# A change to a kernel

A Trainium2 kernel in raw Bass for eight cores. Each change is traced through the code before it is run; then its result is given, and at the end why.

## The inputs

From the reference program:

~~~python
kernel_name = 'mk_seq_preln_d1_jaxref_2048_d084f5'
def setup_inputs(seed: int = 0):
    np.random.seed(seed)
    _w = jnp.asarray
    def _L0_attn_setup():
        import jax, jax.numpy as jnp
        import numpy as np
        N_KV_HEAD = 8
        GROUP_SIZE = 4
        ROPE_BASE = 10000.0
        def _rope(x):
            t, d = (x.shape[-2], x.shape[-1])
            j = jnp.arange(d // 2, dtype=jnp.float32)
            theta = jnp.asarray(ROPE_BASE, jnp.float32) ** (-2.0 * j / d)
            pos = (jnp.arange(t, dtype=jnp.float32) + 1.0)[:, None]
            ang = pos * theta[None, :]
            C = jnp.concatenate([ang, ang], axis=-1)
            x2 = jnp.concatenate([-x[..., d // 2:], x[..., :d // 2]], axis=-1)
            return x * jnp.cos(C) + x2 * jnp.sin(C)
        key = jax.random.key(seed)
        ks = jax.random.split(key, 9)
        b, t, e = (2, 2048, 2048)
        kv = e // GROUP_SIZE
        s_in = 1.0 / np.sqrt(e)
        return {'x': jax.random.normal(ks[0], (b, t, e), jnp.float32), 'Wq': jax.random.normal(ks[1], (e, e), jnp.float32) * s_in, 'bq': jax.random.normal(ks[2], (e,), jnp.float32) * 0.01, 'Wk': jax.random.normal(ks[3], (kv, e), jnp.float32) * s_in, 'bk': jax.random.normal(ks[4], (kv,), jnp.float32) * 0.01, 'Wv': jax.random.normal(ks[5], (kv, e), jnp.float32) * s_in, 'bv': jax.random.normal(ks[6], (kv,), jnp.float32) * 0.01, 'Wo': jax.random.normal(ks[7], (e, e), jnp.float32) * s_in, 'bo': jax.random.normal(ks[8], (e,), jnp.float32) * 0.01}
    _L0_attn_in = _L0_attn_setup()
    def _L0_ffn_setup():
        import jax, jax.numpy as jnp
        import numpy as np
        D_HIDDEN = 2048
        D_EXPERT = 1408
        N_EXPERTS = 8
        TOP_K = 2
        N_SHARED = 2
        D_SHARED = D_EXPERT * N_SHARED
        key = jax.random.key(seed)
        ks = jax.random.split(key, 8)
        s = 0.02
        return {'x': jax.random.normal(ks[0], (4, 2048, D_HIDDEN), dtype=jnp.float32), 'W_g': jax.random.normal(ks[1], (D_HIDDEN, N_EXPERTS), dtype=jnp.float32) * s, 'Wg': jax.random.normal(ks[2], (N_EXPERTS, D_HIDDEN, D_EXPERT), dtype=jnp.float32) * s, 'Wu': jax.random.normal(ks[3], (N_EXPERTS, D_HIDDEN, D_EXPERT), dtype=jnp.float32) * s, 'Wd': jax.random.normal(ks[4], (N_EXPERTS, D_EXPERT, D_HIDDEN), dtype=jnp.float32) * s, 'Ws_gate': jax.random.normal(ks[5], (D_HIDDEN, D_SHARED), dtype=jnp.float32) * s, 'Ws_up': jax.random.normal(ks[6], (D_HIDDEN, D_SHARED), dtype=jnp.float32) * s, 'Ws_down': jax.random.normal(ks[7], (D_SHARED, D_HIDDEN), dtype=jnp.float32) * s}
    _L0_ffn_in = _L0_ffn_setup()
    _d = {
        "L0_attn_x": _L0_attn_in["x"],
        "L0_attn_Wq": _L0_attn_in["Wq"],
        "L0_attn_bq": _L0_attn_in["bq"],
        "L0_attn_Wk": _L0_attn_in["Wk"],
        "L0_attn_bk": _L0_attn_in["bk"],
        "L0_attn_Wv": _L0_attn_in["Wv"],
        "L0_attn_bv": _L0_attn_in["bv"],
        "L0_attn_Wo": _L0_attn_in["Wo"],
        "L0_attn_bo": _L0_attn_in["bo"],
        "L0_ffn_W_g": _L0_ffn_in["W_g"],
        "L0_ffn_Wg": _L0_ffn_in["Wg"],
        "L0_ffn_Wu": _L0_ffn_in["Wu"],
        "L0_ffn_Wd": _L0_ffn_in["Wd"],
        "L0_ffn_Ws_gate": _L0_ffn_in["Ws_gate"],
        "L0_ffn_Ws_up": _L0_ffn_in["Ws_up"],
        "L0_ffn_Ws_down": _L0_ffn_in["Ws_down"],
    }
    _x0 = _d["L0_attn_x"]
    _d["L0_attn_x"] = jax.random.normal(jax.random.fold_in(jax.random.key(seed), 1), (4, 2048, 2048), dtype=_x0.dtype)
    del _x0
    return _d
~~~

## The kernel

This version passes the check below. Parts that the changes do not touch are left out, as marked.

~~~python
import numpy as np
import ml_dtypes
import concourse.bass as bass
import concourse.mybir as mybir
from concourse.bass_utils import run_bass_kernel_spmd
F32 = mybir.dt.float32
BF16 = mybir.dt.bfloat16
I32 = mybir.dt.int32
AF = mybir.ActivationFunctionType
OP = mybir.AluOpType
AX = mybir.AxisListType
B, T, E = 4, 2048, 2048
H, G, D = 8, 4, 64
NQ = 1024
NEXP = 8
HID = 1408
NCH = 11
FT = 16
EPS = 1e-5
NEG = -30000.0
S0 = 384
SD = 256
ND = 6
OV0 = NEXP * S0
NSLOT = OV0 + ND * SD
# ... lines 26 to 32 stand in the diff
    def view(self, off, p0, p1, cols, dtype):
        return self.h[p0:p1, off:off + cols * mybir.dt.size(dtype)].bitcast(dtype)
def share(n, parts, k):
    return range(n * k // parts, n * (k + 1) // parts)
def build_program():
    nc = bass.Bass("TRN2", target_bir_lowering=False)
    pe, dve, act, pool, sp = nc.tensor, nc.vector, nc.scalar, nc.gpsimd, nc.sync
    def inp(name, shape, dt=F32):
        return nc.dram_tensor(name, shape, dt, kind="ExternalInput")
    dx = inp("x_tm", [T, E]).ap()
    dWk = inp("Wk_s", [4, 128, 2048]).ap()
    dWv = inp("Wv_s", [4, 128, 2048]).ap()
    dWq = inp("Wq_s", [4, 4, 128, 2048]).ap()
    dWo = inp("Wo_s", [4, 4, 128, 2048]).ap()
    hWg_r = inp("W_g", [E, NEXP])
    dSGU = inp("shared_gu", [2, NCH, 2, 128, E]).ap()
# ... lines 49 to 55 stand in the diff
    dmaskS = inp("maskS", [128, 256], BF16).ap()
    dmaskT = inp("maskT", [128, 512], BF16).ap()
    dconst = inp("consts", [128, 512]).ap()
    dout = nc.dram_tensor("out_tm", [NQ, E], F32, kind="ExternalOutput").ap()
    dx2 = nc.dram_tensor("x2s", [NQ, E], F32).ap()
    dxn2 = nc.dram_tensor("xn2s", [NQ, E], BF16).ap()
# ... lines 62 to 70 stand in the diff
        s = cm.__enter__()
        cms.append(cm)
        return s
    arena_cm = nc.sbuf_tensor("arena", [128, 207 * 1024], mybir.dt.uint8)
    M = Mem(arena_cm.__enter__())
    psum_cm = nc.psum_tensor("psum", [128, 4096], F32)
    psum = psum_cm.__enter__()
    def PS(bank, c0=0, c1=512, p0=0, p1=128):
        return psum[p0:p1, bank * 512 + c0:bank * 512 + c1]
    def PB(bank, c0=0, c1=1024, p0=0, p1=128):
        return psum[p0:p1, bank * 512 + c0 // 2:bank * 512 + c1 // 2].bitcast(BF16)
    O_K, O_V, R_Q, R_W, R_P, R_L = 6144, 38912, 55552, 88320, 153856, 186624
    I128b = M.view(0, 0, 128, 128, BF16)
# ... lines 84 to 101 left out
    lnv = [M.view(4416 + 4 * r, 0, 128, 1, F32) for r in range(4)]
    rstd = [M.view(4432 + 4 * r, 0, 128, 1, F32) for r in range(4)]
    mp = [M.view(4448 + 64 * r, 0, 128, 16, F32).rearrange("p (g c) -> p g c", c=4) for r in range(3)]
    mneg = [M.view(4640 + 16 * r, 0, 128, 4, F32) for r in range(2)]
    mparts = [M.view(4704 + 16 * r, 0, 128, 8, BF16).rearrange("p (g c) -> p g c", c=2) for r in range(2)]
    rz = [M.view(4736 + 16 * r, 0, 128, 4, F32) for r in range(2)]
    st2 = M.view(4768, 0, 128, 24, F32)
    mv2 = M.view(4864, 0, 128, 2, F32)
    lnv2 = M.view(4872, 0, 128, 1, F32)
    rstd2 = M.view(4876, 0, 128, 1, F32)
    w1 = M.view(4880, 0, 128, 8, F32)
    w2 = M.view(4912, 0, 128, 8, F32)
    slot1 = M.view(4944, 0, 128, 8, I32)
# ... lines 115 to 123 stand in the diff
    nc.const_aps.register(F32, 0.0, fc[:, 0:1])
    nc.const_aps.register(F32, EPS, fc[:, 1:2])
    def load_act_set(idx):
        act.add_instruction(mybir.InstLoadActFuncSet(
            name=nc.get_next_instruction_name(), act_func_set_id=idx, ins=[], outs=[]))
    nc.all_engine_barrier()
    x_in = [M.view(R_Q + 8192 * r, 0, 128, E, F32) for r in range(3)]
    xT_odd = [M.view(R_Q + 24576 + 4096 * r, 0, 128, E, BF16) for r in range(2)]
    Wk = M.view(R_W, 0, 128, 8192, BF16)
    Wv = M.view(R_W + 16384, 0, 128, 8192, BF16)
    xT_own = [M.view(R_W + 32768 + 4096 * p, 0, 128, E, BF16) for p in range(8)]
    Wq = [M.view(o, 0, 128, 8192, BF16) for o in (R_P, R_P + 16384, R_W, R_W + 16384)]
    xn = [M.view(R_L + 4096 * r, 0, 128, E, BF16) for r in range(2)]
    tab_own = M.view(R_L + 8192, 0, 128, 1024, F32)
    tab = [M.view(R_L + 12288 + 512 * r, 0, 128, 128, F32) for r in range(3)]
    t1 = M.view(R_L + 13824, 0, 128, 512, F32)
# ... lines 140 to 155 stand in the diff
    s_tabo = sem("own_tables_loaded")
    s_wk = [sem(f"wk_loaded{r}") for r in range(4)]
    s_wv = sem("wv_loaded")
    s_wq = [sem(f"wq_loaded{r}") for r in range(4)]
    s_mv = sem("moments_done")
    s_rstd = sem("rstd_done")
    s_xn = sem("x_normed")
    s_xt = sem("x_turned")
    s_xe = sem("x_turned_copied")
    s_k = sem("k_product_done")
    s_kf = sem("k_product_read")
    s_kr = sem("k_rotated")
    s_kt = sem("k_turned")
    s_ke = sem("k_turned_copied")
    s_v = sem("v_product_done")
    s_ve = sem("v_copied")
    s_q = sem("q_product_done")
    s_qf = sem("q_product_read")
# ... lines 174 to 194 stand in the diff
                sp.wait_ge(s_xn, t - 2)
                sp.dma_start(out=x_in[t % 3], in_=dx[t * 128:(t + 1) * 128, :]).then_inc(s_x[t % 3], 16)
# ... lines 197 to 227 stand in the diff
        for j in range(18):
            if j < 16:
                act.wait_ge(s_mv, j + 1)
                act.activation(out=lnv[j % 4], in_=mv[j % 4][:, 1:2], func=AF.Ln, bias=EPS)
                act.drain()
                act.activation(out=rstd[j % 4], in_=lnv[j % 4], func=AF.Exp, scale=-0.5).then_inc(s_rstd, 1)
            if 1 <= j < 17:
                t = j - 1
                act.wait_ge(s_xt, t + 1)
                if t % 2 == 1 and t >= 5:
                    act.wait_ge(s_v, t - 3)
                act.copy(out=xT(t), in_=psum[:, (t % 2) * 1024:(t % 2) * 1024 + 1024].bitcast(BF16)).then_inc(s_xe, 1)
            if j >= 2:
                t = j - 2
                act.wait_ge(s_v, t + 1)
                act.copy(out=va[:, t, :, 0:64], in_=PS(5).rearrange("p (h d) -> p h d", d=64)).then_inc(s_ve, 1)
                act.wait_ge(s_kt, t + 1)
                act.copy(out=kT[0:64, :, t * 128:(t + 1) * 128],
                         in_=PB(7, 0, 1024, 0, 64).rearrange("p (h t) -> p h t", t=128)).then_inc(s_ke, 1)
    def rope(ps, tb, out):
        p3 = ps.rearrange("p (h d) -> p h d", d=64)
        a3 = t1.rearrange("p (h d) -> p h d", d=64)
        b3 = t2.rearrange("p (h d) -> p h d", d=64)
        dve.tensor_tensor(out=a3, in0=p3, in1=tb[:, 0:64].unsqueeze(1).to_broadcast([128, 8, 64]), op=OP.mult)
        dve.tensor_tensor(out=b3[:, :, 0:32], in0=p3[:, :, 32:64],
                          in1=tb[:, 64:96].unsqueeze(1).to_broadcast([128, 8, 32]), op=OP.mult)
        return dve.tensor_tensor(out=b3[:, :, 32:64], in0=p3[:, :, 0:32],
# ... lines 255 to 260 stand in the diff
                dve.wait_ge(s_rstd, t + 1)
                if t >= 2:
                    dve.wait_ge(s_xt, t - 1)
                dve.tensor_scalar(out=xn[t % 2], in0=x_in[t % 3], scalar1=mv[t % 4][:, 0:1],
                                  scalar2=rstd[t % 4], op0=OP.subtract, op1=OP.mult).then_inc(s_xn, 1)
            if j < 16:
                dve.wait_ge(s_x[j % 3], 16 * (j // 3 + 1))
                for i in range(4):
# ... lines 269 to 279 stand in the diff
                dve.wait_ge(s_k, t + 1)
                rope(PS(4 + 2 * (t % 2)), tab[t % 3], kr).then_inc(s_kf, 1)
                dve.drain()
                if t >= 1:
                    dve.wait_ge(s_kt, t)
                dve.tensor_tensor(out=kr, in0=t1, in1=t2, op=OP.add).then_inc(s_kr, 1)
        dve.wait_ge(s_tabo, 16)
        for c in range(4):
            for p in range(8):
                n = c * 8 + p
                dve.wait_ge(s_q, n + 1)
                dve.drain()
# ... lines 292 to 295 left out
    def one_pe():
# ... lines 297 to 302 left out
                                 xn[t % 2][:, f * 128:(f + 1) * 128], I128b)
            m.then_inc(s_xt, 1)
        pe.wait_ge(s_const, 16)
        turn(0)
        for t in range(16):
            bank = 4 + 2 * (t % 2)
            pe.wait_ge(s_xe, t + 1)
            if t >= 2:
                pe.wait_ge(s_kf, t - 1)
            for f in range(FT):
                if t == 0 and f % 4 == 0:
                    pe.wait_ge(s_wk[f // 4], 16)
# ... lines 315 to 321 stand in the diff
            if t == 0:
                pe.wait_ge(s_wv, 64)
            else:
                pe.wait_ge(s_ve, t)
            for f in range(FT):
                pe.matmul(PS(5), xT(t)[:, f * 128:(f + 1) * 128], Wv[:, f * 512:(f + 1) * 512],
                          start=(f == 0), stop=False)
            pe.matmul(PS(5), ones128[0:2, :], brow[:, 512:1024], start=False, stop=True).then_inc(s_v, 1)
            pe.wait_ge(s_kr, t + 1)
            if t >= 1:
                pe.wait_ge(s_ke, t)
# ... lines 333 to 338 stand in the diff
                n = c * 8 + p
                if n >= 4:
                    pe.wait_ge(s_qf, n - 3)
                elif n == 0:
                    pe.wait_ge(s_xe, 16)
                for f in range(FT):
                    pe.matmul(PS(n % 4), xT_own[p][:, f * 128:(f + 1) * 128], Wq[c][:, f * 512:(f + 1) * 512],
                              start=(f == 0), stop=False)
                pe.matmul(PS(n % 4), ones128[0:2, :], brow[:, 1024 + c * 512:1536 + c * 512],
                          start=False, stop=True).then_inc(s_q, 1)
    one_sync()
    one_pool()
    one_act()
    one_dve()
    one_pe()
    Wo = [M.view(R_W + 16384 * c, 0, 128, 8192, BF16) for c in range(4)]
    PT = [M.view(R_P + 1024 * r, 0, 128, 512, BF16) for r in range(16)]
    y = [M.view(R_P + 16384 + 4096 * r, 0, 128, E, BF16) for r in range(2)]
    yT = M.view(R_P + 24576, 0, 128, E, BF16)
# ... lines 358 to 363 stand in the diff
    PAIR = [7 - s // 8 for s in range(NSTEP)]
    NT = [2 * (PAIR[s] + 1) for s in range(NSTEP)]
    NS = [2 if NT[s] == 2 else 4 * ((NT[s] + 3) // 4) for s in range(NSTEP)]
    TILE0, ITEM0 = [0], [0]
    for s in range(NSTEP):
        TILE0.append(TILE0[-1] + NT[s])
        ITEM0.append(ITEM0[-1] + NS[s])
    NTILE = TILE0[-1]
    LAG = 6
    P_YT, P_WO, P_XT, P_LG, P_END = (0, 11), (22, 42, 62, 82), (123, 134), 145, 161
    P_RSTD, P_NORM = 106, 110
    POST0 = [TILE0[8 * (j + 1)] + LAG + 1 for j in range(8)]
    def post_units(m):
        for j in range(7):
# ... lines 378 to 384 stand in the diff
    s_qt = sem("q_turned")
    s_qe = sem("q_turned_copied")
    s_S = sem("scores_done")
    s_red = sem("scores_reduced")
    s_mm = sem("max_split")
    s_mt = sem("max_turned")
    s_me = sem("max_rows_copied")
    s_ST = sem("turned_scores_done")
    s_exp = sem("exp_done")
    s_av = sem("value_tile_done")
    s_yn = sem("y_normed")
    s_YT = sem("y_half_turned")
    s_ye = sem("y_half_copied")
    s_WO = sem("o_strip_done")
    s_xo = sem("o_strip_added")
    s_xre = sem("x_reloaded")
    s_x2s = sem("x2_stored")
    s_mv2 = sem("x2_moments_done")
    s_rs2 = sem("x2_rstd_done")
    s_xn2 = sem("x2_normed")
    s_xns = sem("norm_stored")
    s_XT = sem("norm_half_turned")
    s_xte = sem("norm_half_copied")
    s_LG = sem("logits_done")
# ... lines 409 to 418 stand in the diff
            if j:
                sp.wait_ge(s_xo, 4 * j)
            sp.dma_start(out=x_re, in_=dx[2 * p * 128:(2 * p + 1) * 128, :]).then_inc(s_xre, 16)
            sp.wait_ge(s_xo, 4 * (j + 1))
            sp.dma_start(out=dx2[rows, :], in_=x2).then_inc(s_x2s, 16)
            sp.wait_ge(s_xn2, j + 1)
            sp.dma_start(out=dxn2[rows, :], in_=xn2).then_inc(s_xns, 16)
    def two_pool():
        pool.wait_ge(s_q, 32)
# ... lines 428 to 434 stand in the diff
            pe.wait_ge(s_qd, (h // 2) * 8 + p + 1)
            if s >= 1:
                pe.wait_ge(s_qe, s)
            if s >= 3:
                pe.wait_ge(s_me, s - 2)
            for g in range(G):
                m = pe.transpose(PB(6, g * 128, (g + 1) * 128, 0, 64),
                                 QX[:, 2 * h + g // 2, p, (g % 2) * 64:(g % 2) * 64 + 64], I128b)
            m.then_inc(s_qt, 1)
        def scores(s, i):
            h, n, nk = s % 8, ITEM0[s] + i, NT[s] * 128
            if i == 0:
# ... lines 447 to 494 left out
        def post(j, q):
            p = 7 - j
            for hf in range(2):
                f = q - P_YT[hf]
                if 0 <= f < 8:
# ... lines 500 to 503 left out
                    elif q == P_YT[1]:
                        pe.wait_ge(s_ye, 2 * j + 1)
                    m = pe.transpose(PB(7, f * 128, (f + 1) * 128),
                                     y[j % 2][:, (8 * hf + f) * 128:(8 * hf + f + 1) * 128], I128b)
                    if f == 7:
                        m.then_inc(s_YT, 1)
            for c in range(4):
                f = q - P_WO[c]
                if f == 0:
                    if c == 0:
                        pe.wait_ge(s_ye, 2 * j + 2)
                        pe.wait_ge(s_wo, 256)
                        pe.wait_ge(s_bo, 16)
                    else:
                        pe.wait_ge(s_xo, 4 * j + c)
                    pe.matmul(PS(7), ones128[0:2, :], borow[:, c * 512:(c + 1) * 512], start=True, stop=False)
                elif 1 <= f < 17:
                    m = pe.matmul(PS(7), yT[:, (f - 1) * 128:f * 128], Wo[c][:, (f - 1) * 512:f * 512],
                                  start=False, stop=(f == 16))
                    if f == 16:
                        m.then_inc(s_WO, 1)
            for hf in range(2):
                f = q - P_XT[hf]
                if 0 <= f < 8:
                    if q == P_XT[0]:
                        pe.wait_ge(s_xn2, j + 1)
                    elif q == P_XT[1]:
                        pe.wait_ge(s_xte, 2 * j + 1)
                    m = pe.transpose(PB(7, f * 128, (f + 1) * 128),
                                     xn2[:, (8 * hf + f) * 128:(8 * hf + f + 1) * 128], I128b)
# ... lines 534 to 549 left out
        pe.matmul(PS(6), zeros128, M.view(0, 0, 128, 512, BF16), start=True, stop=True)
# ... lines 551 to 582 left out
    def two_dve():
        def reduce(s, i):
# ... lines 585 to 595 left out
            if i == NS[s] - 1:
# ... lines 597 to 605 left out
                dve.tensor_tensor(out=mparts[r][:, :, 1], in0=mneg[r], in1=mparts[r][:, :, 0],
                                  op=OP.subtract).then_inc(s_mm, 1)
# ... lines 608 to 618 left out
        def post(j, q):
            p = 7 - j
            for c in range(4):
                if q == P_WO[c] + 16:
                    cs = slice(c * 512, (c + 1) * 512)
# ... lines 624 to 627 left out
                    dve.wait_ge(s_WO, 4 * j + c + 1)
# ... lines 629 to 634 left out
            if q == P_NORM:
                dve.wait_ge(s_rs2, j + 1)
                if j:
                    dve.wait_ge(s_XT, 2 * j)
                    dve.wait_ge(s_xns, 16 * j)
                else:
                    dve.wait_ge(s_zx, 16)
                dve.tensor_scalar(out=xn2, in0=x2, scalar1=mv2[:, 0:1], scalar2=rstd2,
                                  op0=OP.subtract, op1=OP.mult).then_inc(s_xn2, 1)
            if q == P_END - 1:
                dve.wait_ge(s_LG, j + 1)
                dve.tensor_copy(lgt[:, p * 8:(p + 1) * 8], PS(7, 0, 8)).then_inc(s_lg, 1)
        dve.wait_ge(s_q, 32)
        dve.memset(xn2, 0.0).then_inc(s_zt, 1)
        for s in range(2):
# ... lines 650 to 655 stand in the diff
                    for i in share(NS[s + 2], NT[s], k):
                        reduce(s + 2, i)
                if n - LAG + 1 in TILE0[1:]:
                    y_norm(TILE0.index(n - LAG + 1) - 1)
                pu = post_units(n)
                if pu:
                    for q in pu[1]:
                        post(pu[0], q)
        for n in range(NTILE, NTILE + LAG + 1):
            if n - LAG + 1 in TILE0[1:]:
                y_norm(TILE0.index(n - LAG + 1) - 1)
            pu = post_units(n)
            if pu:
# ... lines 669 to 672 left out
    def two_act():
# ... lines 674 to 676 left out
        def copy_max(s):
            act.wait_ge(s_mt, s + 1)
            act.copy(out=qT[s % 4][64:66, :], in_=PB(6, 512, 1024, 0, 2)).then_inc(s_me, 1)
        def exps(s, k):
            n = TILE0[s] + k
            act.wait_ge(s_ST, n + 1)
            if n >= 16:
                act.wait_ge(s_av, n - 15)
            act.activation(out=PT[n % 16], in_=PS(3 + n % 2), func=AF.Exp,
                           bias=othmask if k == NT[s] - 1 else 0.0).then_inc(s_exp, 1)
        def post(j, q):
            p = 7 - j
            for hf in range(2):
                if q == P_YT[hf] + 7:
                    act.wait_ge(s_YT, 2 * j + hf + 1)
                    if j and hf == 0:
                        act.wait_ge(s_WO, 4 * j)
                    act.copy(out=yT[:, hf * 1024:(hf + 1) * 1024], in_=PB(7)).then_inc(s_ye, 1)
            if q == P_RSTD:
                act.wait_ge(s_mv2, j + 1)
                act.activation(out=lnv2, in_=mv2[:, 1:2], func=AF.Ln, bias=EPS)
                act.drain()
                act.activation(out=rstd2, in_=lnv2, func=AF.Exp, scale=-0.5).then_inc(s_rs2, 1)
            for hf in range(2):
                if q == P_XT[hf] + 7:
                    act.wait_ge(s_XT, 2 * j + hf + 1)
                    act.copy(out=QX[:, 8 * hf:8 * hf + 8, p, :],
                             in_=PB(7).rearrange("p (f t) -> p f t", t=128)).then_inc(s_xte, 1)
        for s in range(3):
            copy_q(s)
        copy_max(0)
        for s in range(NSTEP):
# ... lines 709 to 731 left out
    ring = [M.view(R_W + 4096 * r, 0, 128, E, BF16) for r in range(RING)]
    yst = [M.view(178432 + 8192 * r, 0, 128, E, F32) for r in range(2)]
    xg = [M.view(194816 + 4096 * r, 0, 128, E, BF16) for r in range(S0 // 128)]
    sg = [M.view(207104 + 1024 * r, 0, 128, 512, BF16) for r in range(2)]
    hid = M.view(O_K, 0, 128, NCH * NQ, BF16).rearrange("p (c t) -> p c t", t=NQ)
    O_X = O_K + 22528
    xgT = [M.view(O_X + 12288 * r, 0, 128, FT * S0, BF16).rearrange("p (f t) -> p f t", t=S0) for r in range(2)]
    gy = [M.view(o, 0, 128, E, F32) for o in (O_X, O_X + 8192, O_X + 16384, 194816)]
    xrow = [M.view(O_X + 4096 * r if r < 6 else 194816 + 4096 * (r - 6), 0, 128, E, BF16) for r in range(8)]
    rt = [M.view(209152 + 256 * r, 0, 128, 64, F32) for r in range(11)]
    def is_shared(u):
        return u == 0 or u == NU - 1
    def places(u):
        return NQ if is_shared(u) else S0 if u <= NEXP else SD
    def pieces(u):
        return [(0, 512), (512, 512)] if is_shared(u) else [(0, places(u))]
    ITEM, BLK, HALF = [0], [0], [0]
    for u in range(NU):
        ITEM.append(ITEM[-1] + NCH * len(pieces(u)))
        BLK.append(BLK[-1] + places(u) // 128)
        HALF.append(HALF[-1] + (0 if is_shared(u) else 2 * (places(u) // 128)))
    def first_place(u):
        return (u - 1) * S0 if u <= NEXP else OV0 + (u - 1 - NEXP) * SD
    def halves_beside(u, c):
# ... lines 756 to 769 stand in the diff
    s_h = sem("hidden_done")
    s_dn = sem("down_done")
    s_ev = sem("down_read")
    s_ld = [sem(f"rows_loaded{r}") for r in range(2)]
    s_sto = [sem(f"rows_stored{r}") for r in range(2)]
    s_ga = [sem(f"places_loaded{r}") for r in range(S0 // 128)]
    s_xr = [sem(f"norm_reloaded{r}") for r in range(8)]
    s_gt = sem("tokens_half_turned")
    s_gc = sem("tokens_half_copied")
    s_gy = [sem(f"results_gathered{r}") for r in range(4)]
    s_cb = sem("results_read")
    s_rd = sem("logits_shifted")
    s_rex = sem("logits_exp_done")
# ... lines 783 to 786 left out
    def strip_freed(i):
        u, k = i // 33, i % 33
        if k < 22:
            return (s_u if k % 2 else s_g), ITEM[u] + (k // 2 + 1) * len(pieces(u))
        return s_dn, 4 * BLK[u + 1]
    gu_bound = pool.to_reg(NEXP * 22 * 128 - 1)
    dn_bound = pool.to_reg(NEXP * NCH * 128 - 1)
    def strips_pool(lo, hi):
        for i in range(lo, hi):
            u, k, r = i // 33, i % 33, i % RING
            if i >= RING:
                pool.wait_ge(*strip_freed(i - RING))
# ... lines 799 to 819 stand in the diff
        pool.wait_ge(s_slot, 1)
        for p in range(8):
            pool.wait_ge(s_xr[p], 16)
            for sl in (slot1, slot2):
# ... lines 824 to 834 stand in the diff
        pool.wait_ge(s_sto[1], 16 * (last // 2))
        for n in range(16):
            sl = (slot1, slot2)[n % 2]
            if n >= 4:
                pool.wait_ge(s_cb, n - 3)
            pool.indirect_dma_start(
                out=gy[n % 4], out_offset=None, in_=dys,
                in_offset=bass.IndirectOffsetOnAxis(ap=sl[:, n // 2:n // 2 + 1], axis=0)).then_inc(s_gy[n % 4], 16)
    def three_sync():
        def load_places(u):
            if u >= 2:
                sp.wait_ge(s_gt, HALF[u])
            for b in range(places(u) // 128):
                row = first_place(u) + b * 128
                sp.dma_start(out=xg[b], in_=dxs[row:row + 128, :]).then_inc(s_ga[b], 16)
        sp.wait_ge(s_lg, 8)
        sp.wait_ge(s_x2s, 128)
        sp.wait_ge(s_xns, 128)
# ... lines 853 to 867 stand in the diff
        def store(dst, row, n):
            act.wait_ge(s_ev, 4 * (n + 1))
            act.dma_start(out=dst[row:row + 128, :], in_=yst[n % 2]).then_inc(s_sto[n % 2], 16)
        act.wait_ge(s_lg, 8)
        act.wait_ge(s_x2s, 128)
        act.wait_ge(s_xns, 128)
        load(dx2, 0, 0)
        load(dx2, 1, 1)
        act.wait_ge(s_rd, 1)
        act.activation(out=rt[1], in_=rt[0], func=AF.Exp).then_inc(s_rex, 1)
        load_act_set(18)
        for u in range(NU):
            for c in range(NCH):
# ... lines 881 to 886 left out
                for k in halves_beside(u, c):
                    b, hf = k // 2, k % 2
                    act.wait_ge(s_gt, HALF[u + 1] + k + 1)
                    act.copy(out=xgT[(u + 1) % 2][:, 8 * hf:8 * hf + 8, b * 128:(b + 1) * 128],
                             in_=PB(7).rearrange("p (f t) -> p f t", t=128)).then_inc(s_gc, 1)
            nb = places(u) // 128
            if u == NU - 1:
# ... lines 894 to 904 left out
        for r in range(2):
            act.wait_ge(s_sto[r], 16 * ((BLK[NU] + 1 - r) // 2))
    def three_pe():
# ... lines 908 to 917 left out
        for u in range(NU):
            for c in range(NCH):
                for i, (c0, w) in enumerate(pieces(u)):
# ... lines 921 to 925 left out
                    for k, done in ((0, s_g), (1, s_u)):
# ... lines 927 to 929 left out
                        for f in range(FT):
                            rhs = QX[:, f, 4 * i:4 * i + 4, :] if is_shared(u) else xgT[u % 2][:, f, 0:w]
                            m = pe.matmul(PS(2 * (n % 2) + k, 0, w), ring[j % RING][:, f * 128:(f + 1) * 128], rhs,
# ... lines 933 to 936 left out
                for k in halves_beside(u, c):
                    b, hf, n = k // 2, k % 2, HALF[u + 1] + k
                    if hf == 0:
                        uses = sum(1 for v in range(1, u + 2) if b < places(v) // 128)
# ... lines 941 to 943 left out
                    for f in range(8):
                        m = pe.transpose(PB(7, f * 128, (f + 1) * 128),
                                         xg[b][:, (8 * hf + f) * 128:(8 * hf + f + 1) * 128], I128b)
                    m.then_inc(s_gt, 1)
            for b in range(places(u) // 128):
                for q in range(4):
# ... lines 950 to 952 left out
                    for c in range(NCH):
# ... lines 954 to 957 left out
                        m = pe.matmul(PS(4 + n % 3), hid[:, c, b * 128:(b + 1) * 128],
                                      ring[j % RING][:, q * 512:(q + 1) * 512], start=(c == 0), stop=(c == NCH - 1))
                    m.then_inc(s_dn, 1)
    def three_dve():
# ... lines 962 to 967 left out
        def route():
# ... lines 969 to 974 left out
            dve.tensor_tensor(out=e8(d), in0=e8(lgt), in1=over_experts(m1), op=OP.subtract).then_inc(s_rd, 1)
# ... lines 976 to 1003 left out
        def place():
# ... lines 1005 to 1020 left out
            dve.tensor_tensor(out=base, in0=end, in1=nt, op=OP.subtract)
# ... lines 1022 to 1042 left out
            dve.tensor_scalar(out=end, in0=eid, scalar1=float(NCH * 128), scalar2=pid, op0=OP.mult, op1=OP.add)
            dve.drain()
            dve.tensor_copy(idx_gu, nt[:, 0:ND])
            dve.tensor_copy(idx_dn, end[:, 0:ND]).then_inc(s_slot, 1)
        def combine(b):
            n = BLK[NU - 1] + b
# ... lines 1049 to 1059 left out
        for u in range(NU):
            for c in range(NCH):
# ... lines 1062 to 1069 left out
            if u == NU - 1:
                combine(0)
            for b in range(places(u) // 128):
                n = BLK[u] + b
                for q in range(4):
                    cs = slice(q * 512, (q + 1) * 512)
# ... lines 1076 to 1085 left out
                if u == NU - 1 and b < 7:
# ... lines 1087 to 1097 left out
def core_out(c, outputs):
    tok = (np.asarray(own_tiles(c)[0::2])[:, None] * 128 + np.arange(128)[None, :]).ravel()
    return tok, outputs["out_tm"]
def _host_tables(tiles):
    pos = np.asarray(tiles)[:, None] * 128 + np.arange(128)[None, :] + 1.0
    j = np.arange(D // 2, dtype=np.float64)
    ang = pos[:, :, None] * 10000.0 ** (-2.0 * j / D)
    cos, sin = np.cos(ang), np.sin(ang)
    return np.concatenate([cos, cos, -sin, sin], -1).astype(np.float32)
def _host_masks(c):
    q = np.arange(128)
    causal = q[None, :] <= q[:, None]
    other = NEG if c % 2 == 0 else 0.0
    mS = np.concatenate([np.where(causal, 0.0, NEG), np.full((128, 128), other)], 1)
    mT = np.tile(np.where(causal.T, 0.0, NEG), (1, 4))
    return mS.astype(ml_dtypes.bfloat16), mT.astype(ml_dtypes.bfloat16), other
def _host_consts(other):
    raw = np.zeros((128, 2048), np.uint8)
    def put(off, a):
        b = np.ascontiguousarray(a).view(np.uint8).reshape(128, -1)
        raw[:, off:off + b.shape[1]] = b
    r = np.arange(128)
    put(0, np.eye(128).astype(ml_dtypes.bfloat16))
    put(256, (r[:, None] < r[None, :]).astype(ml_dtypes.bfloat16))
    put(512, np.ones((128, 128), ml_dtypes.bfloat16))
    fc = np.zeros((128, 8), np.float32)
    fc[:, 1], fc[:, 2] = EPS, other
    put(1024, fc)
    e = np.arange(8, dtype=np.float32)
    def rows(v):
        return np.tile(np.asarray(v, np.float32).reshape(1, -1), (128, 1))
    put(1056, rows(np.tile(8 - e, 8)))
    put(1312, rows(e[None, :] <= e[:, None]))
    put(1568, rows(e * S0))
    put(1600, rows(OV0 - S0 * (e + 1)))
    put(1632, rows(e))
    put(1664, r.astype(np.float32).reshape(128, 1))
    return raw.view(np.float32)
def _host_strips(W):
    WT = np.asarray(W, np.float32).T
    n = WT.shape[1] // 512
    a = WT.reshape(4, 4, 128, n, 512).transpose(3, 0, 2, 1, 4)
    return np.ascontiguousarray(a.reshape(n, 4, 128, 2048))
def _host_gu(g, u):
    out = np.empty((NCH, 2, 128, E), np.float32)
    for k, w in enumerate((g, u)):
        out[:, k] = w.reshape(FT, 128, NCH, 128).transpose(2, 1, 0, 3).reshape(NCH, 128, E)
    return out
def _host_ffn(Wg, Wu, Wd, Wsg, Wsu, Wsd):
    Wg, Wu, Wd, Wsg, Wsu, Wsd = (np.asarray(w, np.float32) for w in (Wg, Wu, Wd, Wsg, Wsu, Wsd))
    sgu = np.stack([_host_gu(Wsg[:, v * HID:(v + 1) * HID], Wsu[:, v * HID:(v + 1) * HID]) for v in range(2)])
    rgu = np.stack([_host_gu(Wg[e], Wu[e]) for e in range(NEXP)])
    return dict(shared_gu=sgu, shared_dn=np.ascontiguousarray(Wsd.reshape(2, NCH, 128, E)),
                routed_gu=rgu.reshape(-1, E), routed_dn=np.ascontiguousarray(Wd.reshape(-1, E)))
_PROG_CACHE = {}
def kernel(L0_attn_x, L0_attn_Wq, L0_attn_bq, L0_attn_Wk, L0_attn_bk,
           L0_attn_Wv, L0_attn_bv, L0_attn_Wo, L0_attn_bo,
           L0_ffn_W_g, L0_ffn_Wg, L0_ffn_Wu, L0_ffn_Wd,
           L0_ffn_Ws_gate, L0_ffn_Ws_up, L0_ffn_Ws_down):
    x = np.asarray(L0_attn_x, np.float32)
    weights = dict(Wq_s=_host_strips(L0_attn_Wq), Wk_s=_host_strips(L0_attn_Wk)[0],
                   Wv_s=_host_strips(L0_attn_Wv)[0], Wo_s=_host_strips(L0_attn_Wo),
                   W_g=np.asarray(L0_ffn_W_g, np.float32))
# ... lines 1161 to 1167 stand in the diff
        tiles = own_tiles(c)
        tab = _host_tables(tiles)
        mS, mT, other = _host_masks(c)
        m = dict(weights)
        m.update(x_tm=np.ascontiguousarray(x[c // 2].reshape(16, 128, E)[tiles].reshape(T, E)),
                 rope_tab=tab, rope_own=np.ascontiguousarray(tab[0::2].transpose(1, 0, 2).reshape(128, 1024)),
                 maskS=mS, maskT=mT, consts=_host_consts(other))
        in_maps.append(m)
    key = "prog"
    if key not in _PROG_CACHE:
        _PROG_CACHE[key] = build_program()
    nc = _PROG_CACHE[key]
    res = run_bass_kernel_spmd(nc, in_maps, core_ids=list(range(8)))
    out = np.empty((B, T, E), np.float32)
    for c in range(8):
        tok, rows = core_out(c, res.results[c])
        out[c // 2, tok, :] = rows
    return out
~~~

## The check

Each version is built for the chip and then run in the instruction-level simulator with its race detector on. The run must end, and the outputs must be finite and agree with the reference within bounds. A version can fail by a data race, a semaphore race, a deadlock, NaN or inf, wrong values, a read of memory that it has not written, or a refusal by the build. The simulator fills memory that was never written with NaN and refuses most reads of bytes that still belong to an earlier tile.

## Change 1, to the kernel above

~~~diff
--- before.py
+++ after.py
@@ -26,7 +26,6 @@
 NBLK = NSLOT // 128
 NU = 2 + NEXP + ND
 RING = 22
-CONV = 112
 class Mem:
     def __init__(self, handle):
         self.h = handle
@@ -49,7 +48,7 @@
     dSDN = inp("shared_dn", [2, NCH, 128, E]).ap()
     dRGU = inp("routed_gu", [NEXP * NCH * 2 * 128, E]).ap()
     dRDN = inp("routed_dn", [NEXP * NCH * 128, E]).ap()
-    dbias = inp("bias_kvqo", [128, 40]).ap()
+    dbias = inp("bias_kvqo", [1, 5120]).ap()
     dones = inp("ones_rows", [2, H * T], BF16).ap()
     dtab = inp("rope_tab", [16, 128, 128]).ap()
     dtabo = inp("rope_own", [128, 1024]).ap()
@@ -62,9 +61,6 @@
     dacc = nc.dram_tensor("accs", [NQ, E], F32).ap()
     dys = nc.dram_tensor("ys", [NSLOT, E], F32).ap()
     dxs = nc.dram_tensor("xs", [NSLOT, E], BF16).ap()
-    dbhl = nc.dram_tensor("bias_parts", [2, 5120], BF16).ap()
-    dCGU = nc.dram_tensor("routed_gu_bf", [NEXP * NCH * 2 * 128, E], BF16).ap()
-    dCDN = nc.dram_tensor("routed_dn_bf", [NEXP * NCH * 128, E], BF16).ap()
     cms = []
     def sem(name):
         cm = nc.semaphore(name)
@@ -115,9 +111,6 @@
     slot2 = M.view(4976, 0, 128, 8, I32)
     idx_gu = M.view(5008, 0, 128, ND, I32)
     idx_dn = M.view(5040, 0, 128, ND, I32)
-    bias = M.view(5072, 0, 128, 40, F32)
-    bhi = M.view(5232, 0, 128, 40, BF16)
-    blo = M.view(5312, 0, 128, 40, BF16)
     kT = M.view(O_K, 0, 128, H * T, BF16).rearrange("p (h t) -> p h t", t=T)
     va = M.view(O_V, 0, 128, 16 * H * 65, BF16).rearrange("p (t h d) -> p t h d", h=H, d=65)
     QX = M.view(R_Q, 0, 128, FT * NQ, BF16).rearrange("p (f b t) -> p f b t", b=8, t=128)
@@ -140,16 +133,17 @@
     t2 = M.view(R_L + 15872, 0, 128, 512, F32)
     kr = M.view(R_L + 17920, 0, 128, 512, BF16)
     brow = M.view(R_L + 18944, 0, 2, 3072, BF16)
+    braw = M.view(R_Q + 16384, 0, 1, 3072, F32)
+    blo = M.view(R_Q + 28672, 0, 1, 1024, BF16)
+    blo_q = M.view(R_P + 16384, 0, 1, 2048, BF16)
     s_const = sem("consts_loaded")
     s_mask = sem("masks_loaded")
     s_wgr = sem("router_weights_loaded")
     s_bin = sem("bias_loaded")
     s_bs = sem("bias_split")
-    s_bst = sem("bias_parts_stored")
-    s_brow = sem("bias_rows_loaded")
+    s_brow = [sem(f"bias_second_row_moved{r}") for r in range(2)]
     s_ones = sem("ones_column_written")
     s_one2 = sem("ones_rows_loaded")
-    s_cv = [sem(f"expert_rounded{e}") for e in range(NEXP)]
     s_qd = sem("q_rotated")
     s_x = [sem(f"x_loaded{r}") for r in range(3)]
     s_tab = [sem(f"table_loaded{r}") for r in range(3)]
@@ -174,21 +168,20 @@
     def xT(t):
         return xT_own[t // 2] if t % 2 == 0 else xT_odd[(t // 2) % 2]
     def one_sync():
+        sp.dma_start(out=braw, in_=dbias[:, 0:3072]).then_inc(s_bin, 16)
         sp.dma_start(out=x_in[0], in_=dx[0:128, :]).then_inc(s_x[0], 16)
         sp.dma_start(out=M.view(0, 0, 128, 512, F32), in_=dconst).then_inc(s_const, 16)
-        sp.dma_start(out=bias, in_=dbias).then_inc(s_bin, 16)
         sp.dma_start(out=x_in[1], in_=dx[128:256, :]).then_inc(s_x[1], 16)
         for t in range(3):
             sp.dma_start(out=tab[t], in_=dtab[t]).then_inc(s_tab[t], 16)
         sp.dma_start(out=tab_own, in_=dtabo).then_inc(s_tabo, 16)
         sp.dma_start(out=maskS, in_=dmaskS).then_inc(s_mask, 16)
         sp.dma_start(out=maskT, in_=dmaskT).then_inc(s_mask, 16)
+        sp.wait_ge(s_bs, 1)
+        sp.dma_start(out=brow[1:2, 0:1024], in_=blo).then_inc(s_brow[0], 16)
+        sp.wait_ge(s_bs, 2)
+        sp.dma_start(out=brow[1:2, 1024:3072], in_=blo_q).then_inc(s_brow[1], 16)
         sp.dma_start(out=x_in[2], in_=dx[256:384, :]).then_inc(s_x[2], 16)
-        sp.wait_ge(s_bs, 1)
-        for k, part in ((0, bhi), (1, blo)):
-            sp.dma_start(out=dbhl[k].rearrange("(p j) -> p j", j=40), in_=part).then_inc(s_bst, 16)
-        sp.wait_ge(s_bst, 32)
-        sp.dma_start(out=brow, in_=dbhl[:, 0:3072]).then_inc(s_brow, 16)
         sp.dma_start(out=kT[64:66, :, :], in_=dones.rearrange("a (h t) -> a h t", t=T)).then_inc(s_one2, 16)
         for t in range(3, 17):
             if t < 16:
@@ -197,31 +190,22 @@
             if t >= 4:
                 sp.wait_ge(s_kf, t - 3)
                 sp.dma_start(out=tab[(t - 1) % 3], in_=dtab[t - 1]).then_inc(s_tab[(t - 1) % 3], 16)
-    def round_weights(lo, hi):
-        for i in range(lo, hi):
-            e, k = i // 15, i % 15
-            if k < 11:
-                rows = slice(e * 2816 + k * 256, e * 2816 + (k + 1) * 256)
-                pool.dma_start(out=dCGU[rows, :], in_=dRGU[rows, :]).then_inc(s_cv[e], 16)
-            else:
-                rows = slice(e * 1408 + (k - 11) * 352, e * 1408 + (k - 10) * 352)
-                pool.dma_start(out=dCDN[rows, :], in_=dRDN[rows, :]).then_inc(s_cv[e], 16)
     def one_pool():
         for i in range(4):
             pool.dma_start(out=Wk[:, i * 2048:(i + 1) * 2048], in_=dWk[i]).then_inc(s_wk[i], 16)
         for i in range(4):
             pool.dma_start(out=Wv[:, i * 2048:(i + 1) * 2048], in_=dWv[i]).then_inc(s_wv, 16)
         for c in range(2):
+            if c == 1:
+                pool.wait_ge(s_brow[1], 16)
             for i in range(4):
                 pool.dma_start(out=Wq[c][:, i * 2048:(i + 1) * 2048], in_=dWq[c, i]).then_inc(s_wq[c], 16)
         pool.dma_start(out=wgr.rearrange("p (a b) -> p a b", b=8),
                        in_=bass.AP(hWg_r, 0, [[NEXP, 128], [128 * NEXP, FT], [1, NEXP]])).then_inc(s_wgr, 16)
-        round_weights(0, 16)
         pool.wait_ge(s_v, 16)
         for c in range(2, 4):
             for i in range(4):
                 pool.dma_start(out=Wq[c][:, i * 2048:(i + 1) * 2048], in_=dWq[c, i]).then_inc(s_wq[c], 16)
-        round_weights(16, 30)
     def one_act():
         load_act_set(6)
         act.wait_ge(s_const, 16)
@@ -255,6 +239,10 @@
                                  in1=tb[:, 96:128].unsqueeze(1).to_broadcast([128, 8, 32]), op=OP.mult)
     def one_dve():
         dve.memset(va[:, :, :, 64:65], 1.0).then_inc(s_ones, 1)
+        dve.wait_ge(s_bin, 16)
+        dve.tensor_copy(brow[0:1, 0:1024], braw[:, 0:1024])
+        dve.drain()
+        dve.tensor_tensor(out=blo, in0=braw[:, 0:1024], in1=brow[0:1, 0:1024], op=OP.subtract).then_inc(s_bs, 1)
         for j in range(18):
             if 1 <= j < 17:
                 t = j - 1
@@ -269,11 +257,11 @@
                     dve.bn_stats(out=st[j % 3][:, i * 6:(i + 1) * 6], in_=x_in[j % 3][:, i * 512:(i + 1) * 512])
                 dve.drain()
                 dve.bn_aggr(out=mv[j % 4], in_=st[j % 3]).then_inc(s_mv, 1)
-            if j == 0:
-                dve.wait_ge(s_bin, 16)
-                dve.tensor_copy(bhi, bias)
+            if j == 1:
+                dve.tensor_copy(brow[0:1, 1024:3072], braw[:, 1024:3072])
                 dve.drain()
-                dve.tensor_tensor(out=blo, in0=bias, in1=bhi, op=OP.subtract).then_inc(s_bs, 1)
+                dve.tensor_tensor(out=blo_q, in0=braw[:, 1024:3072], in1=brow[0:1, 1024:3072],
+                                  op=OP.subtract).then_inc(s_bs, 1)
             if j >= 2:
                 t = j - 2
                 dve.wait_ge(s_tab[t % 3], 16 * (t // 3 + 1))
@@ -315,7 +303,7 @@
                 pe.matmul(PS(bank), xT(t)[:, f * 128:(f + 1) * 128], Wk[:, f * 512:(f + 1) * 512],
                           start=(f == 0), stop=False)
             if t == 0:
-                pe.wait_ge(s_brow, 16)
+                pe.wait_ge(s_brow[0], 16)
             pe.matmul(PS(bank), ones128[0:2, :], brow[:, 0:512], start=False, stop=True).then_inc(s_k, 1)
             if t < 15:
                 turn(t + 1)
@@ -333,6 +321,7 @@
             for h in range(H):
                 m = pe.transpose(PB(7, h * 128, (h + 1) * 128, 0, 64), kr[:, h * 64:(h + 1) * 64], I128b)
             m.then_inc(s_kt, 1)
+        pe.wait_ge(s_brow[1], 16)
         for c in range(4):
             pe.wait_ge(s_wq[c], 64)
             for p in range(8):
@@ -358,6 +347,8 @@
     xn2 = M.view(R_P + 28672, 0, 128, E, BF16)
     qT = [M.view(R_L + 1024 * r, 0, 128, 512, BF16) for r in range(4)]
     borow = M.view(R_L + 4096, 0, 2, 2048, BF16)
+    boraw = M.view(R_L + 16384, 0, 1, 2048, F32)
+    bolo = M.view(R_P + 24576, 0, 1, 2048, BF16)
     x_re = M.view(R_L + 8192, 0, 128, E, F32)
     x2 = M.view(R_L + 16384, 0, 128, E, F32)
     NSTEP = 64
@@ -378,7 +369,9 @@
             if POST0[j] <= m < POST0[j + 1]:
                 return j, share(P_END, POST0[j + 1] - POST0[j], m - POST0[j])
         return None
-    s_bo = sem("bo_rows_loaded")
+    s_boin = sem("bo_loaded")
+    s_bos = sem("bo_split")
+    s_bo = sem("bo_second_row_moved")
     s_zt = sem("zeros_written")
     s_zx = sem("places_cleared")
     s_wo = sem("wo_loaded")
@@ -409,10 +402,12 @@
     s_lg = sem("logits_copied")
     def two_sync():
         sp.wait_ge(s_qd, 32)
-        sp.dma_start(out=borow, in_=dbhl[:, 3072:5120]).then_inc(s_bo, 16)
+        sp.dma_start(out=boraw, in_=dbias[:, 3072:5120]).then_inc(s_boin, 16)
         sp.wait_ge(s_zt, 1)
         sp.dma_start(out=dxs.rearrange("(p a) e -> p a e", p=128),
                      in_=xn2.unsqueeze(1).to_broadcast([128, NBLK, E])).then_inc(s_zx, 16)
+        sp.wait_ge(s_bos, 1)
+        sp.dma_start(out=borow[1:2, :], in_=bolo).then_inc(s_bo, 16)
         for j in range(8):
             p = 7 - j
             rows = slice(p * 128, (p + 1) * 128)
@@ -428,7 +423,6 @@
         for c in range(4):
             for i in range(4):
                 pool.dma_start(out=Wo[c][:, i * 2048:(i + 1) * 2048], in_=dWo[c, i]).then_inc(s_wo, 16)
-        round_weights(30, CONV)
     def two_pe():
         def turn_q(s):
             p, h = PAIR[s], s % 8
@@ -650,6 +644,11 @@
             for i in range(NS[s]):
                 reduce(s, i)
         for s in range(NSTEP):
+            if s == 2:
+                dve.wait_ge(s_boin, 16)
+                dve.tensor_copy(borow[0:1, :], boraw)
+                dve.drain()
+                dve.tensor_tensor(out=bolo, in0=boraw, in1=borow[0:1, :], op=OP.subtract).then_inc(s_bos, 1)
             for k in range(NT[s]):
                 n = TILE0[s] + k
                 if s + 2 < NSTEP:
@@ -756,14 +755,9 @@
         if u + 1 < NU and 5 <= c < 5 + HALF[u + 2] - HALF[u + 1]:
             return [c - 5]
         return []
-    def by_sync(i):
-        return 1 <= i // 33 <= NEXP
     def strip_here(i):
-        r = i % RING
-        same = sum(by_sync(k) == by_sync(i) for k in range(r, i + 1, RING))
-        return (s_fs if by_sync(i) else s_fp)[r], 16 * same
-    s_fp = [sem(f"strip_loaded_by_pool{r}") for r in range(RING)]
-    s_fs = [sem(f"strip_loaded_by_sync{r}") for r in range(RING)]
+        return s_f[i % RING], 16 * (i // RING + 1)
+    s_f = [sem(f"strip_loaded{r}") for r in range(RING)]
     s_g = sem("gate_done")
     s_u = sem("up_done")
     s_si = sem("silu_done")
@@ -799,21 +793,18 @@
             if is_shared(u):
                 v = 0 if u == 0 else 1
                 rows = dSGU[v, k // 2, k % 2] if k < 22 else dSDN[v, k - 22]
-                pool.dma_start(out=ring[r], in_=rows).then_inc(s_fp[r], 16)
+                pool.dma_start(out=ring[r], in_=rows).then_inc(s_f[r], 16)
+            elif u <= NEXP:
+                rows = (dRGU[((u - 1) * 22 + k) * 128:((u - 1) * 22 + k + 1) * 128, :] if k < 22 else
+                        dRDN[((u - 1) * NCH + k - 22) * 128:((u - 1) * NCH + k - 21) * 128, :])
+                pool.dma_start(out=ring[r], in_=rows).then_inc(s_f[r], 16)
             else:
                 j = u - 1 - NEXP
-                table, idx, k0, bound = (dCGU, idx_gu, k, gu_bound) if k < 22 else (dCDN, idx_dn, k - 22, dn_bound)
+                table, idx, k0, bound = (dRGU, idx_gu, k, gu_bound) if k < 22 else (dRDN, idx_dn, k - 22, dn_bound)
                 pool.indirect_dma_start(
                     out=ring[r], out_offset=None, in_=table,
                     in_offset=bass.IndirectOffsetOnAxis(ap=idx[:, j:j + 1], axis=0),
-                    element_offset=k0 * 128 * E, bounds_check=bound, oob_is_err=False).then_inc(s_fp[r], 16)
-    def strips_sync(u, lo, hi):
-        for k in range(lo, hi):
-            i = 33 * u + k
-            sp.wait_ge(*strip_freed(i - RING))
-            rows = (dCGU[((u - 1) * 22 + k) * 128:((u - 1) * 22 + k + 1) * 128, :] if k < 22 else
-                    dCDN[((u - 1) * NCH + k - 22) * 128:((u - 1) * NCH + k - 21) * 128, :])
-            sp.dma_start(out=ring[i % RING], in_=rows).then_inc(s_fs[i % RING], 16)
+                    element_offset=k0 * 128 * E, bounds_check=bound, oob_is_err=False).then_inc(s_f[r], 16)
     def three_pool():
         pool.wait_ge(s_WO, 32)
         strips_pool(0, RING)
@@ -824,11 +815,7 @@
                 pool.indirect_dma_start(
                     out=dxs, out_offset=bass.IndirectOffsetOnAxis(ap=sl[:, p:p + 1], axis=0),
                     in_=xrow[p], in_offset=None).then_inc(s_sc, 16)
-        round_weights(CONV, 15 * NEXP)
-        strips_pool(RING, 33)
-        for e in range(NEXP):
-            pool.wait_ge(s_cv[e], 240)
-        strips_pool(33 * (NEXP + 1), 33 * NU)
+        strips_pool(RING, 33 * NU)
         last = BLK[NU - 1]
         pool.wait_ge(s_u, ITEM[NU - 1])
         pool.wait_ge(s_sto[0], 16 * ((last + 1) // 2))
@@ -853,15 +840,8 @@
         for p in range(8):
             sp.dma_start(out=xrow[p], in_=dxn2[p * 128:(p + 1) * 128, :]).then_inc(s_xr[p], 16)
         sp.wait_ge(s_sc, 256)
-        load_places(1)
         for u in range(1, NU - 1):
-            if u <= NEXP:
-                sp.wait_ge(s_cv[u - 1], 240)
-                strips_sync(u, 0, 8)
-            if u + 1 < NU - 1:
-                load_places(u + 1)
-            if u <= NEXP:
-                strips_sync(u, 8, 33)
+            load_places(u)
     def three_act():
         def load(src, b, n):
             act.dma_start(out=yst[n % 2], in_=src[b * 128:(b + 1) * 128, :]).then_inc(s_ld[n % 2], 16)
@@ -1161,7 +1141,7 @@
     weights.update(_host_ffn(L0_ffn_Wg, L0_ffn_Wu, L0_ffn_Wd, L0_ffn_Ws_gate,
                              L0_ffn_Ws_up, L0_ffn_Ws_down))
     weights["bias_kvqo"] = np.concatenate(
-        [np.asarray(b, np.float32) for b in (L0_attn_bk, L0_attn_bv, L0_attn_bq, L0_attn_bo)]).reshape(128, 40)
+        [np.asarray(b, np.float32) for b in (L0_attn_bk, L0_attn_bv, L0_attn_bq, L0_attn_bo)]).reshape(1, 5120)
     weights["ones_rows"] = np.ones((2, H * T), ml_dtypes.bfloat16)
     in_maps = []
     for c in range(8):
~~~

### Trace

1. The diff, in order.
 - `CONV` goes. `dbias` becomes `[1, 5120]`. `dbhl`, `dCGU`, `dCDN` and the old `bias`, `bhi`, `blo` tiles go.
 - New tiles for stage one: `braw` (R_Q+16384), `blo` (R_Q+28672), `blo_q` (R_P+16384). `s_bst` and `s_cv` go; `s_brow` becomes a pair.
 - `one_sync` loads `braw` first, moves two bias rows, and then loads `x_in[2]`.
 - `round_weights` goes. `one_pool` waits on `s_brow[1]` before `Wq[1]`.
 - `one_dve` splits K/V bias before its loop and Q bias at j=1. `one_pe` waits on the two semaphores.
 - Stage two gains `boraw` (R_L+16384), `bolo` (R_P+24576), `s_boin`, `s_bos`; `s_bo` now counts the row move. DVE splits at s=2.
 - Stage three uses one semaphore list `s_f`, with all strips on Pool from the fp32 tables; SP no longer loads strips. The host reshapes the bias to (1, 5120).

2. Bias layout. The concatenation is bk 512, bv 512, bq 2048, bo 2048. Columns 0:3072 go to `braw`, and PE reads `brow[:, 0:512]`, `512:1024` and `1024 + c * 512`. Columns 3072:5120 go to `boraw`. Shapes agree: [1,3072] and [1,2048]. The flat order is that of the old reshape, so the values hold.

3. Legality of the split. `dve.tensor_tensor(out=blo, in0=braw[:, 0:1024], in1=brow[0:1, 0:1024]...)` has both SBUF inputs starting at partition 0, one quadrant, so the Vector hang rule for inputs in different quadrants is not met. The copy and the subtraction are parted by `dve.drain()`. The moves to partition 1 are bf16 to bf16 DMAs on SP, with no cast, which the Trainium skill reserves to the GpSimd queue.

4. `braw` covers R_Q+16384 to R_Q+28672: all of `x_in[2]` (8192 bytes) and `xT_odd[0]` (4096 bytes). Can the load of `x_in[2]` overtake a reader? SP issues it after `sp.wait_ge(s_bs, 2)`; the second increment is on the Q subtraction, the last reader of `braw`. Closed.
 `xT_odd[0]` is `xT(1)`. ACT writes it after `s_xt` reaches 2, so after turn(1), which transposes `xn[1]`. DVE writes `xn[1]` at j=2, after the j=1 split in its strict FIFO queue. The wait of `turn` on `s_xn` is in lines left out, but those are unchanged and `xn[1]` must exist first.

5. `blo` lies in `xT_odd[1]`, which is `xT(3)`. Its reader is the first row move, ending in `s_brow[0]`. PE waits `s_brow[0]` at t=0 before `turn(t + 1)`; ACT's write of `xT(3)` needs `s_xt` 4, which follows. Ordered.
 `blo_q` lies in the first 4096 bytes of `Wq[1]`. Pool holds that load with `pool.wait_ge(s_brow[1], 16)`, the full completion count of the move. Ordered too.

6. Could the new waits close a cycle? `s_brow[1]` needs `s_bs` 2, so DVE at j=1, which needs `s_rstd` 1, `s_x[0]` and `s_x[1]`. SP issues those loads before its first wait, and ACT needs only `s_const` and `s_mv`. Pool's Wk, Wv and Wq[0] are already issued. DVE first needs `x_in[2]` at j=2, after the split. No cycle. PE reads row 0 of `brow` after `s_brow`, which follows DVE's copy through `s_bs`.

7. `boraw`, 8192 bytes from R_L+16384, overlays `t2`, `kr` and `brow` of stage one, and partition 0 of `x2` later. SP issues it after `s_qd` 32. Each q rotation follows `s_q`, whose increment is on the matmul that reads `brow`, so PE is past `brow` and `kr`. The last byte is 186624+24576 = 211200, below 211968. `x2` is first written by DVE in post, after n=128; the split is at s=2, n=32, on the same engine, with `dve.drain()` calls between the two. Ordered. `borow[0:1]` sits in the old `xn[1]`, whose PE readers end before `s_q` 32. Fine.

8. `bolo`, 4096 bytes at R_P+24576, is exactly `yT` at partition 0. Writer: the DVE subtraction at s=2, then `s_bos` 1. Reader: `sp.dma_start(out=borow[1:2, :], in_=bolo).then_inc(s_bo, 16)`. Next writer: ACT, `act.copy(out=yT[:, hf * 1024:(hf + 1) * 1024], in_=PB(7))`. What keeps that write after the DMA's read?
 For j=0, hf=0 ACT waits only `act.wait_ge(s_YT, 1)`; the `if j and hf == 0` wait is skipped. `s_YT` comes from PE's transposes of `y`, fed by DVE's normalisation. This orders DVE's write of `bolo` before ACT's, but not the DMA's read.
 The printed wait on `s_bo` is PE's `pe.wait_ge(s_bo, 16)` at q = 22, and just before it PE waits `s_ye` 2, which ACT raises after both halves of `yT` are written. So that wait comes too late.

9. Is there another route from the SP queue to ACT before that copy? SP issues the bo move, then `x_re`; its issue order is not completion order, and `s_xre` is a different semaphore whose DVE use belongs to adding the o strips, after `yT`. `s_zx` is waited by DVE at `P_NORM` = 110, later still, and belongs to an earlier DMA. Lines 500 to 503 and 674 to 676 are left out; they are unchanged, and before the change `s_bo` guarded only `borow`, which no step ahead of q=22 needs. In time the copy runs at n near 135 or later, long after n=32, so values would come out right; but no semaphore orders the pair.

10. Stage three, briefly. `strip_here` returns `s_f[i % RING], 16 * (i // RING + 1)`; Pool loads every i in order, so trip i=0 gives 16, i=22 gives 32. Each reload waits `strip_freed(i - RING)`, so two loads never share a semaphore in flight. The fp32 tables cast on GpSimd, and their shapes match the removed bf16 tables, so `element_offset` and the bounds hold. `load_places(u)` runs for u = 1 to NU-2, with `s_gt` at `HALF[u]` from u=2. No new cycle appears.

11. Weighing. The stage-one overlays are each closed by a wait. The `bolo` overlay on `yT` has no printed order between the SP DMA's read and ACT's first write. The forecast is that the race detector reports this pair; the remaining doubt is an unseen wait or a detector that judges by overlap in time.

Verdict before the run: it fails with a data race (chance of passing: 13 in 100).

### Result

The version failed with a data race.

~~~text
RaceCondition: Single-core race (core 0)
WRITE(arena) without proper synchronization with prior op READ(arena) that updates bo_second_row_moved to 16, but this WRITE only waited on bo_second_row_moved >= 0. The prior op is SDMA packets on HWDGE queue of SP (qSPDynamicHW) engines 0,1,2,3,4,5,6,7,8,9,10,11,12,13,14,15 (#42 on engine 0).
Prior Instruction I-2459 :  SP DMACopy out=[dt.bfloat16@arena_set+201344:[[105984, 1], [128, 16], [1, 128]]] in=[dt.bfloat16@arena_set+89216:[[105984, 1], [128, 16], [1, 128]]] queue=qSPDynamicHW mode=Copy oob_is_err=True cce_op=AluOpType.bypass single_packet=False ant_dge_precooked=False  update:S[bo_second_row_moved]+=16
Current Instruction I-12869 : ACT TensorCopy out=[dt.bfloat16@arena_set+89216:[[105984, 128], [1, 1024]]] in=[dt.bfloat16@psum_set+7168:[[8192, 128], [1, 1024]]]  update:S[y_half_copied]++1
~~~

## Trying a fix

Step 8 of the trace found this fault. I-2459 is the `bolo` move raising `bo_second_row_moved` (`s_bo`) to 16; I-12869 is ACT's first `yT` copy, at byte 2 * 89216 = 178432 = R_P + 24576. ACT must wait for `s_bo` 16 before j = 0, hf = 0.

~~~diff
--- before.py
+++ after.py
@@ -689,6 +689,6 @@
                 if q == P_YT[hf] + 7:
                     act.wait_ge(s_YT, 2 * j + hf + 1)
-                    if j and hf == 0:
-                        act.wait_ge(s_WO, 4 * j)
+                    if hf == 0:
+                        act.wait_ge(s_WO if j else s_bo, 4 * j if j else 16)
                     act.copy(out=yT[:, hf * 1024:(hf + 1) * 1024], in_=PB(7)).then_inc(s_ye, 1)
             if q == P_RSTD:
~~~

The full count 16 means that the move has read `bolo`, and ACT's queue carries the order to the second half. No cycle is seen: the move needs `s_boin`, `s_zt` and DVE's split at s = 2, and the first post unit comes after n = 128. The later `s_WO` waits stay. The remaining risk is a second fault in stage three, which the stopped run may have hidden, above all in the new strip order; the printed counts there agree. Chance of passing: 88 in 100.

The patched version passed the check.

The pass confirms that ACT's wait for `s_bo` 16 orders the `yT` copy after the read of `bolo`, and the check found no second fault behind it, in stage three or elsewhere; the patched version was not run on a chip. The patch cures the fault with one wait, at j = 0 and hf = 0, and keeps the whole change. It gives up only the freedom of that first copy to run before the row move is complete.

## Why change 1 failed

The deciding rule is from the Trainium skill's DMA page: only the full semaphore count shows that a DMA has finished. Before the change nothing but `yT` used those bytes then, since `borow` came from `dbhl`, so its first writer needed no wait for a DMA.

On a chip a late read would put `y` values into the low part of the bias. The read is issued long before the copy, behind an 18,874,368-byte zero fill on the same queue, so whether it would be late is not run and unclear.

The trace in hindsight. Step 8 decided it, and step 9 rightly ruled out issue order and the other semaphores. Step 9 left the unseen lines 500 to 503 and 674 to 676 open; the failing result shows that no wait there orders the pair. Its statement that values "would come out right" rested on timing and was not run. Step 11's doubt about a detector that judges by overlap in time is settled: it judged by semaphores. The patched version's pass agrees with steps 4 to 7 and 10, which found the other overlays and the new strip order sound.

To carry over. When a change parks a temporary in a later tile's bytes and a DMA reads it, check that the first writer of that later tile is ordered after the DMA's read. A wait for the DMA's full count does this, whether the writer makes it or an engine that the writer then waits for. A wait on the DMA's result that comes only after that first write does not protect its source.
